# Reordering the vector engine's later-group loop and running the late rank matmuls one group further ahead on the tensor engine

A Trainium2 kernel in raw Bass, reviewed for correctness before it was run.

## The reference

~~~python
import numpy as np
import jax
import jax.numpy as jnp
def _softmax(x, axis=-1):
    return jax.nn.softmax(x, axis=axis)
def _gelu(x):
    return jax.nn.gelu(x, approximate=True)
def _silu(x):
    return jax.nn.silu(x)
def _sigmoid(x):
    return jax.nn.sigmoid(x)
def _layernorm(x, axis=-1, eps=1e-05):
    m = jnp.mean(x, axis=axis, keepdims=True)
    v = jnp.var(x, axis=axis, keepdims=True)
    return (x - m) / jnp.sqrt(v + eps)
def _scatter_add(tgt, idx, src, axis=0):
    return tgt.at[idx].add(src)
def _segment_sum(src, seg, n):
    return jax.ops.segment_sum(src, seg, n)
kernel_name = 'mk_gps_d1_gnn_r32_65b0d6'
def setup_inputs(seed: int=0):
    np.random.seed(seed)
    _w = jnp.asarray
    def _rec_inputs():
        import jax
        import jax.numpy as jnp
        _gk = jax.random.key(seed)
        x = -0.0002117 + 1 * jax.random.normal(jax.random.fold_in(_gk, 1), (3125, 256), jnp.float32)
        _s = jax.random.randint(jax.random.fold_in(_gk, 2), (25000,), 0, 3125, jnp.int32)
        _d = jax.random.randint(jax.random.fold_in(_gk, 3), (25000,), 0, 3125, jnp.int32)
        _loop = jnp.arange(3125, dtype=jnp.int32)
        src = jnp.concatenate([_s, _d, _loop])
        dst = jnp.concatenate([_d, _s, _loop])
        _o = jnp.argsort(dst, stable=True)
        src = src[_o]
        dst = dst[_o]
        edge_weight = jax.random.uniform(jax.random.fold_in(_gk, 12), (53125,), jnp.float32, 0.0, 1)
        return (x, src, dst, edge_weight)
    x, src, dst, edge_weight = _rec_inputs()
    def _L0_gnn_setup():
        import jax, jax.numpy as jnp
        import numpy as np
        N_NODES = 3125
        N_EDGES = 100000
        D_IN = 256
        D_OUT = 256
        key = jax.random.key(seed)
        k1, k2, k3, k4, k5 = jax.random.split(key, 5)
        X = jax.random.normal(k1, (N_NODES, D_IN), dtype=jnp.float32)
        edge_row = jax.random.randint(k2, (N_EDGES,), 0, N_NODES, dtype=jnp.int32)
        edge_col = jax.random.randint(k3, (N_EDGES,), 0, N_NODES, dtype=jnp.int32)
        edge_val = jax.random.uniform(k4, (N_EDGES,), dtype=jnp.float32)
        W = jax.random.normal(k5, (D_OUT, D_IN), dtype=jnp.float32) * (6.0 / (D_IN + D_OUT)) ** 0.5
        b = jnp.zeros((D_OUT,), dtype=jnp.float32)
        return {'X': X, 'edge_row': edge_row, 'edge_col': edge_col, 'edge_val': edge_val, 'W': W, 'b': b}
    _L0_gnn_all = _L0_gnn_setup()
    _L0_gnn_in = {k: v for k, v in _L0_gnn_all.items() if k in ('W', 'b')}
    del _L0_gnn_all
    def _L0_mix_setup():
        import jax, jax.numpy as jnp
        import numpy as np
        N, F, C, H = (32, 128, 256, 8)
        D = C // H
        EPS_ATTN = 1e-06
        EPS_LN = 1e-05
        def layer_norm(x, g, b):
            mu = jnp.mean(x, axis=-1, keepdims=True)
            var = jnp.var(x, axis=-1, keepdims=True)
            return (x - mu) * jax.lax.rsqrt(var + EPS_LN) * g + b
        key = jax.random.key(seed)
        ks = jax.random.split(key, 8)
        s = 1.0 / np.sqrt(C)
        return {'x': jax.random.normal(ks[0], (N, F, C), jnp.float32), 'Wqkv': jax.random.uniform(ks[1], (3 * C, C), jnp.float32, -s, s), 'ln1_g': jnp.ones((C,), jnp.float32), 'ln1_b': jnp.zeros((C,), jnp.float32), 'W1': jax.random.uniform(ks[2], (C, C), jnp.float32, -s, s), 'b1': jax.random.uniform(ks[3], (C,), jnp.float32, -s, s), 'W2': jax.random.uniform(ks[4], (C, C), jnp.float32, -s, s), 'b2': jax.random.uniform(ks[5], (C,), jnp.float32, -s, s), 'ln2_g': jnp.ones((C,), jnp.float32), 'ln2_b': jnp.zeros((C,), jnp.float32)}
    _L0_mix_all = _L0_mix_setup()
    _L0_mix_in = {k: v for k, v in _L0_mix_all.items() if k in ('Wqkv', 'ln1_g', 'ln1_b', 'W1', 'b1', 'W2', 'b2', 'ln2_g', 'ln2_b')}
    del _L0_mix_all
    def _L0_ffn_setup():
        import math
        import jax, jax.numpy as jnp
        import numpy as np
        CAPACITY_FACTOR = 1.25
        TOP_K = 2
        LN_EPS = 1e-05
        def _layer_norm(x, gamma, beta):
            mu = jnp.mean(x, axis=-1, keepdims=True)
            var = jnp.var(x, axis=-1, keepdims=True)
            return (x - mu) * jax.lax.rsqrt(var + LN_EPS) * gamma + beta
        key = jax.random.key(seed)
        ks = jax.random.split(key, 4)
        B, S, D, F, E = (8, 128, 256, 512, 8)
        x = jax.random.normal(ks[0], (B, S, D), dtype=jnp.float32)
        Wr = jax.random.normal(ks[1], (D, E), dtype=jnp.float32) / np.sqrt(D)
        br = jnp.zeros((E,), jnp.float32)
        W1 = jax.random.normal(ks[2], (E, D, F), dtype=jnp.float32) / np.sqrt(D)
        b1 = jnp.zeros((E, F), jnp.float32)
        W2 = jax.random.normal(ks[3], (E, F, D), dtype=jnp.float32) / np.sqrt(F)
        b2 = jnp.zeros((E, D), jnp.float32)
        gamma = jnp.ones((D,), jnp.float32)
        beta = jnp.zeros((D,), jnp.float32)
        return {'x': x, 'Wr': Wr, 'br': br, 'W1': W1, 'b1': b1, 'W2': W2, 'b2': b2, 'gamma': gamma, 'beta': beta}
    _L0_ffn_all = _L0_ffn_setup()
    _L0_ffn_in = {k: v for k, v in _L0_ffn_all.items() if k in ('Wr', 'br', 'W1', 'b1', 'W2', 'b2', 'gamma', 'beta')}
    del _L0_ffn_all
    return {'x': x, 'src': src, 'dst': dst, 'edge_weight': edge_weight, 'L0_gnn_W': _L0_gnn_in['W'], 'L0_gnn_b': _L0_gnn_in['b'], 'L0_mix_Wqkv': _L0_mix_in['Wqkv'], 'L0_mix_ln1_g': _L0_mix_in['ln1_g'], 'L0_mix_ln1_b': _L0_mix_in['ln1_b'], 'L0_mix_W1': _L0_mix_in['W1'], 'L0_mix_b1': _L0_mix_in['b1'], 'L0_mix_W2': _L0_mix_in['W2'], 'L0_mix_b2': _L0_mix_in['b2'], 'L0_mix_ln2_g': _L0_mix_in['ln2_g'], 'L0_mix_ln2_b': _L0_mix_in['ln2_b'], 'L0_ffn_Wr': _L0_ffn_in['Wr'], 'L0_ffn_br': _L0_ffn_in['br'], 'L0_ffn_W1': _L0_ffn_in['W1'], 'L0_ffn_b1': _L0_ffn_in['b1'], 'L0_ffn_W2': _L0_ffn_in['W2'], 'L0_ffn_b2': _L0_ffn_in['b2'], 'L0_ffn_gamma': _L0_ffn_in['gamma'], 'L0_ffn_beta': _L0_ffn_in['beta']}
def reference(x, src, dst, edge_weight, L0_gnn_W, L0_gnn_b, L0_mix_Wqkv, L0_mix_ln1_g, L0_mix_ln1_b, L0_mix_W1, L0_mix_b1, L0_mix_W2, L0_mix_b2, L0_mix_ln2_g, L0_mix_ln2_b, L0_ffn_Wr, L0_ffn_br, L0_ffn_W1, L0_ffn_b1, L0_ffn_W2, L0_ffn_b2, L0_ffn_gamma, L0_ffn_beta):
    import jax
    import jax.numpy as jnp
    def _L0_gnn_ref(X, edge_row, edge_col, edge_val, W, b):
        import jax, jax.numpy as jnp
        import numpy as np
        N_NODES = 3125
        N_EDGES = 100000
        D_IN = 256
        D_OUT = 256
        msgs = edge_val[:, None] * X[edge_col]
        h = jax.ops.segment_sum(msgs, edge_row, num_segments=N_NODES)
        return h @ W.T + b
    def _L0_mix_ref(x, Wqkv, ln1_g, ln1_b, W1, b1, W2, b2, ln2_g, ln2_b):
        import jax, jax.numpy as jnp
        import numpy as np
        N, F, C, H = (32, 128, 256, 8)
        D = C // H
        EPS_ATTN = 1e-06
        EPS_LN = 1e-05
        def layer_norm(x, g, b):
            mu = jnp.mean(x, axis=-1, keepdims=True)
            var = jnp.var(x, axis=-1, keepdims=True)
            return (x - mu) * jax.lax.rsqrt(var + EPS_LN) * g + b
        n, f, c = x.shape
        qkv = jnp.einsum('nfc,oc->nfo', x, Wqkv)
        q, k, v = jnp.split(qkv, 3, axis=-1)
        q = q.reshape(n, f, H, D)
        k = k.reshape(n, f, H, D)
        v = v.reshape(n, f, H, D)
        q = jax.nn.elu(q) + 1.0
        k = jax.nn.elu(k) + 1.0
        kv = jnp.einsum('nshd,nshm->nhmd', k, v)
        ksum = jnp.sum(k, axis=1)
        z = 1.0 / (jnp.einsum('nlhd,nhd->nlh', q, ksum) + EPS_ATTN)
        t = jnp.einsum('nlhd,nhmd,nlh->nlhm', q, kv, z)
        t = t.reshape(n, f, c)
        x1 = layer_norm(t + x, ln1_g, ln1_b)
        h = jax.nn.gelu(jnp.einsum('nfc,oc->nfo', x1, W1) + b1, approximate=False)
        y = jnp.einsum('nfc,oc->nfo', h, W2) + b2
        return layer_norm(y + x1, ln2_g, ln2_b)
    def _L0_ffn_ref(x, Wr, br, W1, b1, W2, b2, gamma, beta):
        import math
        import jax, jax.numpy as jnp
        import numpy as np
        CAPACITY_FACTOR = 1.25
        TOP_K = 2
        LN_EPS = 1e-05
        def _layer_norm(x, gamma, beta):
            mu = jnp.mean(x, axis=-1, keepdims=True)
            var = jnp.var(x, axis=-1, keepdims=True)
            return (x - mu) * jax.lax.rsqrt(var + LN_EPS) * gamma + beta
        B, S, D = x.shape
        E = Wr.shape[1]
        N = B * S
        K = TOP_K
        logits = jnp.mean(x, axis=1) @ Wr + br
        routing_weights = jax.nn.softmax(logits, axis=-1)
        capacity = float(math.ceil(N * CAPACITY_FACTOR / E))
        expected_loads = routing_weights.sum(axis=0) * (N / B)
        scale = jnp.where(expected_loads > capacity, capacity / expected_loads, 1.0)
        routing_weights = jax.nn.softmax(routing_weights * scale, axis=-1)
        rw_tok = jnp.broadcast_to(routing_weights[:, None, :], (B, S, E)).reshape(N, E)
        top_w, top_i = jax.lax.top_k(rw_tok, K)
        top_w = jax.nn.softmax(top_w, axis=-1)
        xf = x.reshape(N, D)
        h = jax.nn.gelu(jnp.einsum('nd,edf->enf', xf, W1) + b1[:, None, :], approximate=False)
        y = jnp.einsum('enf,efd->end', h, W2) + b2[:, None, :]
        w_dense = jnp.zeros((N, E), x.dtype).at[jnp.arange(N)[:, None], top_i].add(top_w)
        out = jnp.einsum('ne,end->nd', w_dense, y).reshape(B, S, D)
        out = _layer_norm(out + x, gamma, beta)
        return out
    xn = _layernorm(x, axis=-1)
    x = x + _L0_gnn_ref(xn, src, dst, edge_weight, L0_gnn_W, L0_gnn_b) + _L0_mix_ref(xn[None], L0_mix_Wqkv, L0_mix_ln1_g, L0_mix_ln1_b, L0_mix_W1, L0_mix_b1, L0_mix_W2, L0_mix_b2, L0_mix_ln2_g, L0_mix_ln2_b)[0]
    x = x + _L0_ffn_ref(_layernorm(x, axis=-1)[None], L0_ffn_Wr, L0_ffn_br, L0_ffn_W1, L0_ffn_b1, L0_ffn_W2, L0_ffn_b2, L0_ffn_gamma, L0_ffn_beta)[0]
    return x
_drawn_inputs = setup_inputs
def setup_inputs(seed=0):
    import zlib
    import numpy as np
    out = dict(_drawn_inputs(seed))
    spreads = {'L0_gnn_b': (0.0, 0.362),
     'L0_mix_ln1_g': (1.0, 0.2),
     'L0_mix_ln1_b': (0.0, 0.374),
     'L0_mix_ln2_g': (1.0, 0.2),
     'L0_mix_ln2_b': (0.0, 0.389),
     'L0_ffn_br': (0.0, 0.1),
     'L0_ffn_b1': (0.0, 0.8),
     'L0_ffn_b2': (0.0, 0.702),
     'L0_ffn_gamma': (1.0, 0.2),
     'L0_ffn_beta': (0.0, 0.446)}
    factors = {'L0_mix_Wqkv': 8.0, 'L0_mix_b1': 24.791, 'L0_mix_b2': 7.294, 'L0_ffn_Wr': 8.0}
    for name, (base, spread) in spreads.items():
        noise = np.random.default_rng([zlib.crc32(name.encode()), seed]).standard_normal(out[name].shape)
        drawn = base * np.exp(spread * noise) if base else spread * noise
        out[name] = jnp.asarray(drawn.astype(out[name].dtype))
    for name, factor in factors.items():
        out[name] = (out[name] * factor).astype(out[name].dtype)
    return out
~~~

## The kernel before

This version passed the check below.

Parts that the change does not touch are left out, as marked.

~~~python
import concourse.bass as bass
from concourse import mybir
from contextlib import ExitStack, contextmanager
def gps_layer_program(nc, x, row, col, weight, gnn_wT, gnn_b, qkv_wT, ln1_g, ln1_b, mix_w1T, mix_b1,
                      mix_w2T, mix_b2, ln2_g, ln2_b, router_w, router_b, exp_w1, exp_b1, exp_w2, exp_b2,
                      ffn_g, ffn_b, out, xg_dram):
    f32, bf16, i32, u32 = mybir.dt.float32, mybir.dt.bfloat16, mybir.dt.int32, mybir.dt.uint32
    f32r = mybir.dt.float32r
    ALU, ACT, AX = mybir.AluOpType, mybir.ActivationFunctionType, mybir.AxisListType
    P = 128
    N, C = out.shape
    TILES = x.shape[0] // P
    PAIRS = TILES // 2
    LAST = N - (TILES - 1) * P
    H, HD = 8, C // 8
    HH = H // 2
    CC = C // P
    EPS_ATTN, EPS_LN = 1e-6, 1e-5
    NE, FF = exp_w1.shape[0], exp_w1.shape[2]
    FJ = FF // P
    TOPK = 2
    CAPACITY = float(-(-N * 5 // (4 * NE)))
    EK = row.shape[1]
    GC = 13
    NG = EK // GC
    LC = 64
    assert NG * GC == EK and NG % 4 == 0 and TILES + GC + (TILES * (P - 1)) // P <= LC
    GS = 4
    SETS = NG // GS
    CH = GS * GC
    QS4, CQ = SETS // 2, 2 * CH
    assert CQ <= P and CH <= P // 2 and QS4 * TILES <= 512 and 2 * SETS * TILES + 2 * TILES <= 512 and NG // 2 * TILES <= 512
    HAND = 6
    HANDS = 3
    RC = HANDS * HAND
    ROUNDS = 2 * PAIRS
    GA = NG // QS4
    COLS_A = GA * GC + TILES - 1
    COLS = COLS_A + (NG - GA) * GC + TILES - 1
    BIDS = -(-COLS // RC)
    HANDS_A = COLS_A // HAND
    PER = HAND // 2
    PAIRS_A = HANDS_A * PER
    LATER = NG - GA
    assert GA == 8 and GA == 2 * GS and COLS_A % 2 == 0 and COLS % 2 == 0 and COLS <= 512
    VE = P + HH
    NH = TOPK * FJ
    BLK = 2 * P
    UPS = 4
    NBLK = N // BLK
    EARLY = PAIRS // 2
    assert NBLK == PAIRS and NBLK % 2 == 0 and NH == 8
    ctx = ExitStack()
    with ctx:
        def sb(name, shape, dt=f32):
            return scope.enter_context(nc.sbuf_tensor(name, shape, dt))
        def sem(name):
            return ctx.enter_context(nc.semaphore(name))
        scope = ctx
        X = sb("X", [P, TILES * C])
        XN = sb("XN", [P, TILES * C])
        XS = sb("XS", [P, 2, C])
        ST = sb("ST", [P, TILES * 6])
        MV = sb("MV", [P, TILES, 2])
        SD = sb("SD", [P, TILES])
        RS = sb("RS", [P, TILES])
        NM = sb("NM", [P, TILES])
        ROWC = sb("ROWC", [P, 5, C])
# ... lines 69 to 80 left out
        RW = sb("RW", [P, CC, NE])
        RB = sb("RB", [1, NE])
# ... lines 83 to 85 left out
        XT = sb("XT", [P, CC, 2, P])
        XGS = sb("XGS", [P, 2, 2, C])
        QKVW = sb("QKVW", [P, CC, 3 * C])
        GW = sb("GW", [P, CC, C])
        L1G = sb("L1G", [P, CC])
        L1B = sb("L1B", [P, CC])
        GNB = sb("GNB", [P, C])
# ... lines 93 to 97 left out
        BID = sb("BID", [1, BIDS, -(-RC // 4) * 4], i32)
        VX = sb("VX", [P, 2, CC, VE])
        ARENA = sb("ARENA", [P, 8464])
# ... lines 101 to 110 left out
        EBIGF, EE_AT, LB, DCB = arena(0, EK), EK, arena(2016, NG, TILES), arena(2816, NG, TILES)
        EE = arena(EE_AT, 2 * SETS, GS, TILES)
        OIB, ASB, LHB = arena(0, 2, GC, P), arena(3328, 2, GC, P), arena(6656, 2, GC, LC)
        RING, SEL = arena(0, RC, C), arena(4608, 2 * HAND, P)
        SW, SLO = arena(6144, COLS), arena(6144 + COLS, COLS)
        SPI, SLI, SIX = (arena(6144 + k * COLS, COLS).bitcast(i32) for k in (2, 3, 4))
        assert EE_AT + 2 * NG * TILES <= 2016 and 6144 + 5 * COLS <= 8464 and RC * C <= 4608
        scope = ctx.enter_context(ExitStack())
        EROW = sb("EROW", [P, EK], i32)
        ECOL = sb("ECOL", [P, EK], i32)
        EW = sb("EW", [P, EK])
        EBI = sb("EBI", [P, EK], i32)
        EBF = sb("EBF", [P, EK], bf16)
        LANE = sb("LANE", [P, EK])
        LCOL = sb("LCOL", [P, EK])
        EPC = sb("EPC", [P, EK])
        ECOLF, EROWF = LCOL, LANE
        SLOT = sb("SLOT", [P, EK])
        SLOTI = EBI
        TMPI = sb("TMPI", [P, EK], i32)
        JMAP = sb("JMAP", [P, NG])
        JPAIR = sb("JPAIR", [P, NG // 2])
        OH = sb("OH", [P, TILES, EK], bf16)
        MT = sb("MT", [P, SETS, TILES, GC], bf16)
        SELJ = sb("SELJ", [P, GS, P], bf16)
        PRD = sb("PRD", [P, 2, TILES, GC])
        LHA = sb("LHA", [P, 2, GC, LC])
        OIA = sb("OIA", [P, 2, GC, P])
        GSW = sb("GSW", [P, 2, P])
        GSP = sb("GSP", [P, 2, P])
        OJ = sb("OJ", [P, 2, COLS])
        sort_scope = scope
        scope = ctx.enter_context(ExitStack())
        CNT = sb("CNT", [P, QS4, TILES], bf16)
        TRI = sb("TRI", [P, 6, P], bf16)
        PLACE = sb("PLACE", [P, GS, GC])
        MKF = sb("MKF", [P, GC])
        MK = sb("MK", [P, GC], bf16)
# ... lines 149 to 152 left out
        TCH = sb("TCH", [P, SETS, TILES])
        LINC = sb("LINC", [P, SETS, TILES])
        LOFF = sb("LOFF", [P, SETS, TILES])
        LREL = sb("LREL", [P, SETS, TILES])
        S0 = sb("S0", [P, SETS, TILES])
        S0I = sb("S0I", [P, SETS, TILES], i32)
        TP = sb("TP", [P, SETS, TILES], bf16)
        DC = sb("DC", [P, SETS, TILES])
        DD = sb("DD", [P, SETS, TILES])
        NBI = sb("NBI", [P, 2, TILES], i32)
        NBF = sb("NBF", [P, 2, TILES])
        CBI = sb("CBI", [P, 2, TILES])
        CB = sb("CB", [P, 2, TILES])
        CBD = sb("CBD", [P, 2, TILES])
        CBP = sb("CBP", [P, 2])
        CMP = sb("CMP", [P, COLS])
        scope.close()
        scope = sort_scope
        ASA = sb("ASA", [P, 2, GC, P])
        LD = sb("LD", [P, GC, P])
# ... lines 173 to 176 left out
        QT = sb("QT", [P, CC, TILES * P])
        NK = sb("NK", [P, 2, C])
        EXK = sb("EXK", [P, 2, C])
        KS = sb("KS", [P, 2, C])
        NQ = sb("NQ", [P, CC, 2 * P])
        QR = sb("QR", [P, CC, 2 * P])
        KR = sb("KR", [P, 2, C])
        EQ = sb("EQ", [P, CC, 2 * P])
        KVM = sb("KVM", [P, CC, VE])
        DEN = sb("DEN", [P, 2, H])
        RZ = sb("RZ", [P, 2, H])
        TX = sb("TX", [P, 2, C])
        TN = sb("TN", [P, 2, C])
# ... lines 190 to 194 left out
        HS = sb("HS", [P, CC, 2, P])
# ... lines 196 to 200 left out
        QH = sb("QH", [P, CC, TILES * P], f32r)
        QL = sb("QL", [P, CC, TILES * P], f32r)
        MEANR = sb("MEANR", [1, C])
        NMS = sb("NMS", [P, 1])
        MEAN = sb("MEAN", [P, CC])
        R = sb("R", [1, 12, NE])
        RI = sb("RI", [1, NE], u32)
        WB = sb("WB", [P, TOPK])
# ... lines 209 to 213 left out
        HF = sb("HF", [P, UPS, BLK])
        Y = sb("Y", [P, 2, C])
        YN = sb("YN", [P, 2, C])
        YO = sb("YO", [P, 2, C])
# ... lines 218 to 227 left out
        HFH = [HFH0, sb("HFH1", [P, NH, BLK], f32r)]
        HFL = [HFL0, sb("HFL1", [P, NH, BLK], f32r)]
        bank = [ctx.enter_context(nc.psum_tensor(f"bank{n}", [P, 512], f32)) for n in range(8)]
# ... lines 231 to 278 left out
        placed = [sem(f"placed{j}") for j in range(2)]
        lanes_ready = sem("lanes_ready")
        table_done = sem("table_done")
        slots_ready = sem("slots_ready")
# ... lines 283 to 350 left out
        WEIGHTS_IN = 16 * 12
# ... lines 352 to 356 left out
        X_PARTS = ((0, TILES // 2), (TILES // 2, TILES))
        BATCHES = ((0, 6), (6, 14), (14, 22), (22, TILES))
        AHEAD = 8
        EL_AFTER, LB_AFTER, ED_AFTER, BID_AFTER = 6, 8, 9, 12
        RANKS_PER_TILE = (2, 3)
        EARLY_RANKS = GA // 2
        W_PS = (NG - 4) * GC
        assert P + W_PS <= 512
        A_PAIRS, B_PAIRS = 6, 7
        B_FIRST = PAIRS_A + A_PAIRS * PAIRS
# ... lines 367 to 388 left out
        def upto(n):
            return PAIRS_A * n // LATER
        def span_of(G):
            return (0, COLS_A) if G < GA else (COLS_A, COLS)
# ... lines 393 to 468 left out
        def _(pool):
# ... lines 470 to 529 left out
            def group_columns(G):
# ... lines 531 to 534 left out
                made = pool.tensor_tensor(into[:, :, LC:2 * LC], lh, per_chunk(EPC, G, LC), ALU.mult)
                if G < GA and G % 2:
                    made = pool.tensor_tensor(into[:, :, 0:LC], lh, per_chunk(EW, G, LC), ALU.mult)
                made.then_inc(ap_ready, 1)
            def gather(c):
                r, at = divmod(c, RC)
                k = at % HAND
                if r and k % 2 == 0:
                    pair = (c - RC) // 2
                    pool.wait_ge(chunk_mm[pair % 2], pair // 2 + 1)
# ... lines 545 to 553 left out
            issued = 0
            for n in range(LATER):
                so_far = min(COLS_A, 2 * upto(n + 1) + 8)
                for c in range(issued, so_far):
                    gather(c)
                issued = so_far
                if n + 1 < LATER:
                    group_columns(GA + n + 1)
            for c in range(issued, COLS_A):
# ... lines 563 to 583 left out
        def _(act):
# ... lines 585 to 616 left out
            for t in range(TILES):
                xg_tile(t)
                if t == LB_AFTER:
                    for n in range(2):
                        act.wait_ge(el_done, n + 1)
                        act.copy(LB[:, n * NG // 2:(n + 1) * NG // 2, :],
                                 bank[6 + n][:, 0:NG // 2 * TILES].rearrange("p (g b) -> p g b", b=TILES)).then_inc(lb_ready, 1)
            xg_evacuate(TILES - 2)
            xg_evacuate(TILES - 1)
            chain = Chain(act, act_step)
            act.wait_ge(lanes_ready, 1)
            def lanes(G, last):
                if before(G) >= 0:
# ... lines 630 to 649 left out
            for n in range(LATER):
                G = GA + n
                if G % 4 == 0:
                    act.wait_ge(lanes_ready, G // 4)
                if n >= 2:
                    evacuate(G - 2)
                if G % 4 != 3:
                    lanes(G, last)
                    last = G
            evacuate(NG - 2)
            evacuate(NG - 1)
            for s in range(2):
                act.wait_ge(g_done[s], PAIRS + (s == 0))
# ... lines 663 to 772 left out
            def hidden(b, ns, width=BLK):
                par = b % 2
                for n in ns:
                    s = n % UPS
                    act.wait_ge(up_done, b * NH + (n + 1))
                    if b or n >= UPS:
                        act.wait_ge(hl_ready, b * NH + (n + 1 - UPS))
                    if n == 0 and b >= 2:
                        act.wait_ge(down_done[0], b - 1)
                        act.wait_ge(down_done[1], b - 1)
# ... lines 783 to 790 left out
        def _(dve):
            chain = Chain(dve, dve_step)
            V = nc.vector
# ... lines 794 to 882 left out
            def group_columns():
                half = NG // 2
                for n in range(2):
                    dve.wait_ge(lb_ready, n + 1)
# ... lines 887 to 907 left out
            def slot_rank(g):
# ... lines 909 to 916 left out
                for s in range(2):
                    dve.wait_ge(rank_read[s], g + 1)
                    chain.mark(V.tensor_reduce(SLOT[:, at(s)], PRD[:, s, :, :].rearrange("p b k -> p k b"), AX.X, ALU.add))
            def late_rank(q):
                n, G = EARLY_RANKS + q, GA + q
                at = slice(G * GC, (G + 1) * GC)
# ... lines 923 to 927 left out
                chain.mark(V.tensor_reduce(SLOT[:, at], PRD[:, G % 2, :, :].rearrange("p b k -> p k b"), AX.X, ALU.add))
            def slots_of(lo, hi):
                at = slice(lo * GC, hi * GC)
                chain.settle()
# ... lines 932 to 935 left out
                chain.mark(V.tensor_copy(LCOL[:, at], TMPI[:, at]))
                V.tensor_copy(LANE[:, at], SLOTI[:, at]).then_inc(lanes_ready, 1)
                chain.settle()
            def local_columns(G):
                of = before(G)
                if of >= 0:
# ... lines 942 to 944 left out
                V.tensor_tensor(buffer_of(LHA, LHB, G), per_row(LC), per_chunk(LCOL, G, LC), ALU.is_equal).then_inc(lh_ready, 1)
            def edge_lanes(G):
                if before(G) >= 0:
                    dve.wait_ge(grp_done, before(G) + 1)
                V.tensor_tensor(buffer_of(OIA, OIB, G), per_row(P), per_chunk(LANE, G, P), ALU.is_equal).then_inc(oi_ready[G % 4], 1)
            def edge_weights(G):
                at = G if G < NG - 4 else G - (NG - 4)
                if G == NG - 4:
                    dve.wait_ge(as_ready, weighed(G - 1))
                    chain.link(V.tensor_copy(ew_ps[:, 0:4 * GC], EW[:, W_PS:EK]))
                dve.wait_ge(lh_ready, G + 1)
                if before(G) >= 0:
                    dve.wait_ge(grp_done, before(G) + 1)
                V.tensor_tensor(buffer_of(ASA, ASB, G)[:, :, 0:LC], buffer_of(LHA, LHB, G), per_chunk(ew_ps, at, LC), ALU.mult).then_inc(as_ready, 1)
            def pair_columns(G):
                j, (lo, hi) = G // 2 % 2, span_of(G)
                dve.wait_ge(placed[j], G // 4)
                V.tensor_scalar(OJ[:, j, lo:hi], iota_c[:, lo:hi], JPAIR[:, G // 2:G // 2 + 1], None, ALU.is_equal).then_inc(oj_ready[j], 1)
            def table(n, lo, hi):
                at = slice(lo, hi)
                dve.wait_ge(table_done, n)
                chain.mark(V.tensor_copy(SW[:, at], bank[6][:, at]))
                chain.link(V.tensor_copy(SPI[:, at], bank[7][:, at]))
                chain.mark(V.tensor_scalar(SLI[:, at], SPI[:, at], P - 1, None, ALU.bitwise_and))
                V.tensor_scalar(SIX[:, at], SPI[:, at], 7, None, ALU.arith_shift_right).then_inc(slots_ready, 1)
                chain.settle()
                chain.link(V.tensor_copy(SLO[:, at], SLI[:, at]))
            for g in range(EARLY_RANKS):
                slot_rank(g)
            group_columns()
            column_buckets()
            chain.mark(V.tensor_copy(iota_ps, iota[:, :]))
            chain.mark(V.tensor_copy(ew_ps, EW[:, 0:W_PS]))
            dve.wait_ge(epc_ready, 1)
            slots_of(0, GA)
            dve.wait_ge(lanes_ready, 1)
            for G in range(4):
                local_columns(G)
                edge_lanes(G)
                if G % 2 == 0:
                    edge_weights(G)
            pair_columns(0)
            pair_columns(2)
            for G in range(4, GA):
                local_columns(G)
                if G % 2:
                    edge_lanes(G)
                else:
                    edge_weights(G)
                late_rank(G - 4)
            slots_of(GA, GA + 4)
            dve.wait_ge(lanes_ready, 2)
            pair_columns(4)
            pair_columns(6)
            local_columns(GA)
            edge_weights(GA)
            def targets(r, cols=RC):
                _, base = nc.values_load_multi_w_load_instructions(
                    BID[0:1, bass.ds(r, 1), 0:cols].rearrange("p a c -> p (a c)"), engines=[mybir.EngineType.DVE],
                    min_val=0, max_val=(TILES - 1) * C,
                    skip_runtime_bounds_check_because="BID counts the buckets whose first column is at or before the "
                    "column, less one: the first bucket starts at column 0, so it lies in 0 .. TILES - 1, times C")
                return base
            def select(t, k):
                at = bass.ds(t * HAND + k, 1)
                ins = V.tensor_scalar(SEL[:, t % 2 * HAND + k, :], iota[:, :], SLO[:, at], SW[:, at], ALU.is_equal, ALU.mult)
                if k == HAND - 1 or t * HAND + k == COLS - 1:
                    ins.then_inc(sel_ready, 1)
            def add(base, c):
                pair, half = divmod(c, 2)
                if half == 0:
                    dve.wait_ge(chunk_mm[pair % 2], pair // 2 + 1)
                if c:
                    dve.wait_ge(x_added, c)
                xt = X[:, bass.ds(base[c % RC], C)]
                V.tensor_tensor(xt, pair_bank(pair)[:, half * C:(half + 1) * C], xt, ALU.add).then_inc(x_added, 1)
            base = {}
            def columns(lo, hi):
                for c in range(2 * lo, 2 * hi):
                    t, k = divmod(c, HAND)
                    if c % RC == 0:
                        base[0] = targets(c // RC, min(RC, COLS - c))
                    add(base[0], c)
                    if c + 2 * HAND < (2 * PAIRS_A if hi <= PAIRS_A else COLS):
                        select(t + 2, k)
            def first_hands(t):
                for h in (t, t + 1):
                    for k in range(HAND):
                        select(h, k)
            table(1, 0, COLS_A)
            first_hands(0)
            dve.wait_ge(x_biased, TILES)
            for n in range(LATER):
                G = GA + n
                if n:
                    columns(upto(n - 1), upto(n))
                if n + 4 < LATER:
                    late_rank(n + 4)
                if G % 4 == 3 and G + 1 < NG:
                    slots_of(G + 1, G + 5)
                    dve.wait_ge(lanes_ready, G // 4 + 1)
                if G + 1 < NG:
                    local_columns(G + 1)
                    if (G + 1) % 4 == 3:
                        edge_lanes(G + 1)
                    edge_weights(G + 1)
                if G % 2:
                    pair_columns(G - 1)
            columns(upto(LATER - 1), upto(LATER))
            table(2, COLS_A, COLS)
            first_hands(HANDS_A)
            def a_feature(i, slots):
                m = len(slots)
                dve.wait_ge(ek_ready, i + 1)
                if i:
                    dve.wait_ge(kvacc_done, i)
                V.tensor_tensor(KS[:, 0:m, :], KR[:, 0:m, :], EXK[:, 0:m, :], ALU.add).then_inc(ks_ready, 1)
                n = len(slots) * P
                dve.wait_ge(eq_ready, i + 1)
                V.tensor_tensor(QT[:, :, toks(2 * i, n)], QR[:, :, 0:n], EQ[:, :, 0:n], ALU.add).then_inc(qt_ready, 1)
            for i in range(PAIRS):
                p = a_at(i)
                columns(p, p + 4)
                a_feature(i, (0, 1))
                columns(p + 4, p + A_PAIRS)
            p = b_at(0)
            columns(p, p + 2)
            a_feature(PAIRS, (0,))
            dve.wait_ge(kv_summed, 1)
            for c in range(CC):
                ins = V.tensor_tensor(KVM[:, c, :], bank[4][:, c * VE:(c + 1) * VE], hmask[:, :], ALU.mult)
                ins.then_inc(kvm_ready, 1)
            def links(steps, carried=False):
                for step in steps:
                    for op in step:
                        ins = op()
                    chain.mark(ins)
                    if carried and step is steps[-1]:
                        settle_for_aggr()
                    else:
                        chain.settle()
            def aggregate(m, slots, var):
                for s in slots:
                    ins = V.bn_aggr(MV2[:, m, s, :], ST2[:, m, s, :])
                ins.then_inc(var, 1)
            def b_attend(i, slots):
                per_s = lambda f: [lambda s=s: f(s) for s in slots]
                dve.wait_ge(t_done, i + 1)
                if i:
                    dve.wait_ge(x1_ready, i)
                ps = lambda s: bank[1 + s][:, 0:CC * VE].rearrange("p (c n) -> p c n", n=VE)
                links([
                    per_s(lambda s: V.tensor_scalar(DEN[:, s, :].rearrange("p (c h) -> p c h", c=CC), ps(s)[:, :, P:VE], EPS_ATTN, None, ALU.add)),
                    per_s(lambda s: V.reciprocal(RZ[:, s, :], DEN[:, s, :])),
                    [lambda s=s, c=c: V.tensor_tensor(
                        TX[:, s, c * P:(c + 1) * P].rearrange("p (h d) -> p h d", d=HD),
                        ps(s)[:, c, 0:P].rearrange("p (h d) -> p h d", d=HD),
                        RZ[:, s, c * HH:(c + 1) * HH].rearrange("p (h o) -> p h o", o=1).to_broadcast([P, HH, HD]), ALU.mult)
                        for s in slots for c in range(CC)],
                    per_s(lambda s: V.tensor_tensor(TX[:, s, :], TX[:, s, :], XN[:, tile(2 * i + s)], ALU.add)),
                    per_s(lambda s: V.bn_stats(ST2[:, 0, s, :], TX[:, s, :])),
                ], carried=True)
                aggregate(0, slots, var1)
            def b_x1(i, slots):
                n = len(slots)
                dve.wait_ge(sd1, i + 1)
                chain.link(V.reciprocal(RS2[:, 0, 0:n], SD2[:, 0, 0:n]))
                V.scalar_tensor_tensor(out=NM2[:, 0:n], in0=MV2[:, 0, 0:n, 0], scalar=-1.0, in1=RS2[:, 0, 0:n],
                                       op0=ALU.mult, op1=ALU.mult).then_inc(nm1, 1)
            def b_out(i, slots):
                dve.wait_ge(y_done, i + 1)
                links([[lambda s=s: V.bn_stats(ST2[:, 1, s, :], bank[3 + s][:, 0:C]) for s in slots]], carried=True)
                aggregate(1, slots, var2)
                dve.wait_ge(var2, i + 1)
                for s in slots:
                    ins = V.scalar_tensor_tensor(out=TN[:, s, :], in0=bank[3 + s][:, 0:C], scalar=MV2[:, 1, s, 0:1],
                                                 in1=L2G, op0=ALU.subtract, op1=ALU.mult)
                ins.then_inc(y_used, 1)
            def b_update(i, slots, p):
                n = len(slots)
                dve.wait_ge(sd2, i + 1)
                chain.link(V.reciprocal(RS2[:, 1, 0:n], SD2[:, 1, 0:n]))
                dve.wait_ge(x_added, 2 * p)
                dve.wait_ge(y_used, i + 1)
                for s in slots:
                    xt = X[:, tile(2 * i + s)]
                    ins = V.scalar_tensor_tensor(out=xt, in0=TN[:, s, :], scalar=RS2[:, 1, s:s + 1], in1=xt,
                                                 op0=ALU.mult, op1=ALU.add)
                chain.link(ins)
            columns(p + 2, p + 5)
            b_attend(0, (0, 1))
            columns(p + 5, p + 6)
            b_x1(0, (0, 1))
            columns(p + 6, p + B_PAIRS)
# ... lines 1139 to 1317 left out
        def _(pe):
            T = nc.tensor
# ... lines 1320 to 1369 left out
            def rank(g):
                pe.wait_ge(m_ready, 2 * g // GS + 1)
                for s in range(2):
                    G = 2 * g + s
# ... lines 1374 to 1378 left out
            def late_rank(q):
                G = GA + q
                pe.wait_ge(m_ready, G // GS + 1)
                pe.wait_ge(rank_read[1], EARLY_RANKS + q)
                ps = bank[5][:, 0:TILES * GC]
                T.matmul(ps, before_me[:, :], OH[:, :, G * GC:(G + 1) * GC], start=True, stop=False)
                T.matmul(ps, SELJ[:, G % GS, :], MT[:, G // GS, :, :], start=False, stop=True).then_inc(rank_done[1], 1)
            def spread(n, done):
                pe.wait_ge(ee_ready, n + 1)
                for half in range(2):
                    if n:
                        pe.wait_ge(lb_ready, half + 1)
                    T.matmul(bank[6 + half][:, 0:NG // 2 * TILES], ones[0:P // 2, :],
                             EE[0:P // 2, n * SETS + half * SETS // 2:n * SETS + (half + 1) * SETS // 2, :, :].rearrange("p s j b -> p (s j b)"),
                             start=True, stop=True).then_inc(done, 1)
            def bucket_of_columns():
                pe.wait_ge(bid_cmp, 2)
                pe.wait_ge(ed_read, 2)
                T.matmul(bank[6][0:1, 0:COLS], ones[0:TILES, 0:1], CMP[0:TILES, :], start=True, stop=True).then_inc(bid_sum, 1)
            pe.wait_ge(gw_in, 16)
            transpose_xn(0)
            transpose_xn(1)
            ranked = 0
            for t in range(TILES):
                xg_tile(t)
                if t == EL_AFTER:
                    spread(0, el_done)
                if t == ED_AFTER:
                    spread(1, ed_done)
                if t == BID_AFTER:
                    bucket_of_columns()
                while ranked < min(EARLY_RANKS, RANKS_PER_TILE[0] * (t + 1) // RANKS_PER_TILE[1]):
                    rank(ranked)
                    ranked += 1
            pe.wait_ge(bid_ready, 1)
            def group(G):
                of, s = before(G), turn(G)
                if G % 2 == 0 or G >= GA:
                    pe.wait_ge(as_ready, weighed(G))
                pe.wait_ge(ap_ready, G + 1)
                pe.wait_ge(oi_ready[G % 4], G // 4 + 1)
                if of >= 0:
                    pe.wait_ge(gs_ready[of // 2 % 2], moved(of))
                left, right = buffer_of(ASA, ASB, G), buffer_of(OIA, OIB, G)
                for k in range(GC):
                    ins = T.matmul(bank[s][:, 0:P], left[:, k, :], right[:, k, :], start=(k == 0), stop=(k == GC - 1))
                ins.then_inc(grp_done, 1)
            def place(G):
                j, (lo, hi) = G // 2 % 2, span_of(G)
                pe.wait_ge(gs_ready[j], moved(G + 1))
                pe.wait_ge(oj_ready[j], G // 4 + 1)
                T.matmul(bank[6][:, lo:hi], GSW[:, j, :], OJ[:, j, lo:hi], start=False, stop=False, skip_group_check=True)
                T.matmul(bank[7][:, lo:hi], GSP[:, j, :], OJ[:, j, lo:hi], start=False, stop=False, skip_group_check=True).then_inc(placed[j], 1)
            def open_table(lo, hi):
                for n in range(2):
                    T.matmul(bank[6 + n][:, lo:hi], zeros[:, :], iota_c[:, lo:hi], start=True, stop=False)
            def close_table(lo, hi):
                for n in range(2):
                    ins = T.matmul(bank[6 + n][:, lo:hi], zeros[:, :], iota_c[:, lo:hi], start=False, stop=True)
                ins.then_inc(table_done, 1)
            def pairs(lo, hi):
                for pair in range(lo, hi):
                    t, j = divmod(pair, PER)
                    r, h = divmod(t, HANDS)
                    if j == 0:
                        pe.wait_ge(sel_ready, t + 1)
                        pe.wait_ge(gathered[h], 16 * (r * HAND + min(HAND, COLS - t * HAND)))
                    if pair >= 2:
                        pe.wait_ge(x_added, 2 * (pair - 1))
                    for u in range(2):
                        k = 2 * j + u
                        ins = T.matmul(pair_bank(pair)[:, u * C:(u + 1) * C], SEL[:, t % 2 * HAND + k, :], RING[:, h * HAND + k, :],
                                       start=True, stop=True)
                    ins.then_inc(chunk_mm[pair % 2], 1)
            open_table(0, COLS_A)
            for n in range(2):
                pe.wait_ge(xg_evac[n], PAIRS + (n == 0))
            for G in range(GA):
                if G >= 4:
                    late_rank(G - 4)
                group(G)
                if G % 2 and G > 1:
                    place(G - 3)
            place(GA - 2)
            close_table(0, COLS_A)
            late_rank(4)
            pe.wait_ge(slots_ready, 1)
            open_table(COLS_A, COLS)
            for n in range(LATER):
                G = GA + n
                group(G)
                if n and G % 2 == 0:
                    place(G - 2)
                pairs(upto(n), upto(n + 1))
                if n + 5 < LATER:
                    late_rank(n + 5)
            place(NG - 2)
            close_table(COLS_A, COLS)
            pe.wait_ge(w_in, WEIGHTS_IN)
            pe.wait_ge(slots_ready, 2)
            pe.wait_ge(x_added, 2 * PAIRS_A)
            T.matmul(bank[4][:, 0:CC * VE], zeros[:, :], iota_c[:, 0:CC * VE], start=True, stop=False)
            def a_transpose(i, slots):
                if i:
                    pe.wait_ge(a_xt, i)
                for s in slots:
                    ins = transpose_tile(bank[0][:, s * C:(s + 1) * C], XN[:, tile(2 * i + s)])
                ins.then_inc(a_tp, 1)
            def a_project(i, slots):
                pe.wait_ge(a_xt, i + 1)
                if i:
                    pe.wait_ge(ks_ready, i)
                for s in slots:
                    for c in range(CC):
                        ins = T.matmul(bank[2 + s][:, :], XT[:, c, s, :], QKVW[:, c, C:3 * C], start=(c == 0), stop=(c == CC - 1))
                    ins.then_inc(kv_done[s], 1)
                if i:
                    pe.wait_ge(eq_ready, i)
                n = len(slots) * P
                for h in range(CC):
                    for c in range(CC):
                        ins = T.matmul(bank[5][:, h * 2 * P:h * 2 * P + n], QKVW[:, c, h * P:(h + 1) * P],
                                       XT[:, c, 0:len(slots), :], start=(c == 0), stop=(c == CC - 1))
                ins.then_inc(q_done, 1)
            def a_outer(i, slots, rows=P):
                pe.wait_ge(ks_ready, i + 1)
                for s in slots:
                    for c in range(CC):
                        ins = T.matmul(bank[4][:, c * VE:(c + 1) * VE], KS[0:rows, s, c * P:(c + 1) * P], VX[0:rows, s, c, :],
                                       start=False, stop=False, skip_group_check=True)
                ins.then_inc(kvacc_done, 1)
            for i in range(PAIRS):
                p = a_at(i)
                a_transpose(i, (0, 1))
                pairs(p, p + 2)
                a_project(i, (0, 1))
                pairs(p + 2, p + A_PAIRS)
                a_outer(i, (0, 1))
            p = b_at(0)
            a_transpose(PAIRS, (0,))
            pairs(p, p + 2)
            a_project(PAIRS, (0,))
            pairs(p + 2, p + 3)
            a_outer(PAIRS, (0,), LAST)
            T.matmul(bank[4][:, 0:CC * VE], zeros[:, :], iota_c[:, 0:CC * VE], start=False, stop=True).then_inc(kv_summed, 1)
            pairs(p + 3, p + 5)
            pe.wait_ge(kvm_ready, CC)
            pe.wait_ge(qt_ready, PAIRS + 1)
            def b_attend(i, slots):
                if i:
                    pe.wait_ge(var1, i)
                for s in slots:
                    for c in range(CC):
                        ins = T.matmul(bank[1 + s][:, c * VE:(c + 1) * VE], QT[:, c, toks(2 * i + s)], KVM[:, c, :], start=True, stop=True)
                ins.then_inc(t_done, 1)
            def b_transpose(i, slots):
                if i:
                    pe.wait_ge(x1t, i)
                pe.wait_ge(x1_ready, i + 1)
                for s in slots:
                    ins = transpose_tile(bank[0][:, s * C:(s + 1) * C], XS[:, s, :])
                ins.then_inc(x1tp, 1)
            def b_hidden(i, slots):
                n = len(slots) * P
                pe.wait_ge(x1t, i + 1)
                if i:
                    pe.wait_ge(hs_ready, i)
                for h in range(CC):
                    for c in range(CC):
                        ins = T.matmul(bank[5][:, h * 2 * P:h * 2 * P + n], W1[:, c, h * P:(h + 1) * P],
                                       XT[:, c, 0:len(slots), :], start=(c == 0), stop=(c == CC - 1))
                ins.then_inc(h_done, 1)
            def b_project(i, slots):
                pe.wait_ge(hs_ready, i + 1)
                if i:
                    pe.wait_ge(y_used, i)
                for s in slots:
                    for h in range(CC):
                        T.matmul(bank[3 + s][:, 0:C], HS[:, h, s, :], W2[:, h, :], start=(h == 0), stop=False)
                    for c in range(CC):
                        T.matmul(bank[3 + s][:, c * P:(c + 1) * P], XT[:, c, s, :], ident[:, :], start=False, stop=False, skip_group_check=True)
# ... lines 1560 to 1669 left out
def kernel(**inputs):
# ... lines 1671 to 1702 left out
    for name, a in laid.items():
        a = _np.ascontiguousarray(a)
        arrays[f"in_{name}"] = a
        args.append(nc.dram_tensor(f"in_{name}", a.shape, _mybir.dt.from_np(a.dtype), kind="ExternalInput").ap())
    f32 = _mybir.dt.float32
    args.append(nc.dram_tensor("out_0", (n, c), f32, kind="ExternalOutput").ap())
    args.append(nc.dram_tensor("xg_rows", (tiles * 128, c), f32, kind="Internal").ap())
# ... lines 1710 to 1713 left out
~~~

## The change

The loop over the later edge groups should keep the tensor engine supplied. For the next group, the vector engine now builds the local columns and weighted one-hots before it adds the gathered column pairs into `X`. Late ranks run one group further ahead on both engines. Slots for the next four groups are therefore ready one iteration earlier, and `local_columns(G + 1)` can open the loop body even when `G + 1` starts a new set of four.

~~~diff
--- before.py
+++ after.py
@@ -1032,25 +1032,26 @@
                     for k in range(HAND):
                         select(h, k)
             table(1, 0, COLS_A)
             first_hands(0)
+            late_rank(4)
             dve.wait_ge(x_biased, TILES)
             for n in range(LATER):
                 G = GA + n
+                if G + 1 < NG:
+                    local_columns(G + 1)
+                    edge_weights(G + 1)
                 if n:
                     columns(upto(n - 1), upto(n))
-                if n + 4 < LATER:
-                    late_rank(n + 4)
-                if G % 4 == 3 and G + 1 < NG:
-                    slots_of(G + 1, G + 5)
-                    dve.wait_ge(lanes_ready, G // 4 + 1)
-                if G + 1 < NG:
-                    local_columns(G + 1)
-                    if (G + 1) % 4 == 3:
-                        edge_lanes(G + 1)
-                    edge_weights(G + 1)
+                if G % 2 == 0 and G + 1 < NG and (G + 1) % 4 == 3:
+                    edge_lanes(G + 1)
                 if G % 2:
                     pair_columns(G - 1)
+                if n + 5 < LATER:
+                    late_rank(n + 5)
+                if G % 4 == 2 and G + 2 < NG:
+                    slots_of(G + 2, G + 6)
+                    dve.wait_ge(lanes_ready, (n + 2) // 4 + 2)
             columns(upto(LATER - 1), upto(LATER))
             table(2, COLS_A, COLS)
             first_hands(HANDS_A)
             def a_feature(i, slots):
@@ -1462,17 +1463,18 @@
             place(GA - 2)
             close_table(0, COLS_A)
             late_rank(4)
             pe.wait_ge(slots_ready, 1)
+            late_rank(5)
             open_table(COLS_A, COLS)
             for n in range(LATER):
                 G = GA + n
                 group(G)
                 if n and G % 2 == 0:
                     place(G - 2)
                 pairs(upto(n), upto(n + 1))
-                if n + 5 < LATER:
-                    late_rank(n + 5)
+                if n + 6 < LATER:
+                    late_rank(n + 6)
             place(NG - 2)
             close_table(COLS_A, COLS)
             pe.wait_ge(w_in, WEIGHTS_IN)
             pe.wait_ge(slots_ready, 2)
~~~

## The check

The check is the build for the chip, then a run in the instruction-level simulator with its race detector on. The run must end, and the outputs must be finite and agree with the reference within bounds. The ways it can end:

A. it passes
B. a data race: two accesses to the same memory (SBUF, PSUM or DRAM) that nothing orders, a PSUM bank conflict among them
C. a semaphore race: a wait that different increments can meet, or an increment or clear that is not ordered with a wait and can change what the wait sees
D. deadlock or hang: instructions wait on each other for ever, whether the build finds the cycle, the simulator stops, or the run times out
E. NaN or inf turns up in an output or on the way
F. wrong values: finite, but they differ from the reference by more than the check allows
G. a read of memory that was never written or still holds another tile's data, or an access out of bounds
H. the build refuses the kernel: no space, an operand or instruction that the hardware rules do not allow, or a check of the builder such as low-precision accumulation
I. the chip stops the program with an error

## The review, before the run

Sizes: `TILES` = 25, `EK` = 416, `NG` = 32, `GA` = 8, `LATER` = 24, `PAIRS_A` = 63. `upto` runs 0, 2, 5, 7, 10, 13, ..., so each trip has two or three pairs.

**Late ranks.** DVE runs `late_rank(4)` before the loop and `late_rank(n + 5)` for n = 0..18, giving q = 4..23 once each. PE runs 4, then 5 after `slots_ready`, then `late_rank(n + 6)` for n = 0..17, the same set in the same order. PE's rank q waits `rank_read[1]` >= 4 + q, which is DVE's read of q - 1. So `bank[5]` is never rewritten before it has been read. PE's early `late_rank(5)` needs DVE's `late_rank(4)`. That comes after `table(1)`, whose `table_done` and rank 4 matmul PE has already issued. No cycle.

**Slots before use.** `slots_of(G + 2, G + 6)` runs at G = 10, 14, 18, 22, 26. At G = 10 (n = 2) it needs ranks 4..7, and `late_rank(7)` stands just above it. Its opening `chain.settle()` covers the marked reduces. `local_columns(12)` runs at n = 3, after it. The wait `(n + 2) // 4 + 2` gives 3, 4, 5, 6, 7. The increments are 1 for groups 0..7, 2 for 8..11, then one per call, so the values match. ACT's `lanes_ready` >= `G // 4` at G = 12 is also 3 and is now met earlier. The column ranges written in `SLOT`, `TMPI`, `LCOL` and `LANE` are disjoint per call.

**Deadlock, the place of least trust.** `local_columns(G + 1)` and `edge_weights(G + 1)` now stand before `columns(upto(n - 1), upto(n))`.
- PE's third pair in trip n needs pair `upto(n)` added, which DVE does in trip n + 1. Where G + 2 is below `NG`, DVE must first pass `edge_weights(G + 2)`, which waits for `before(G + 2)`. In the later phase the B buffers lie in the arena under `RING`, `SEL` and the tables from `SW` to `SIX`, so only two A buffers remain and `before` is G. PE issues `group(G)` ahead of `pairs` in the same trip, so the wait is met.
- Pool's `group_columns(G)` comes after gathers up to column 2·`upto(n)` + 7. Those need PE pair `upto(n)` - 6 at most, finished by then.
- DVE's tail in trip n waits on `late_rank(n + 5)`, issued at the end of PE trip n - 1. The third pair of that PE trip needs an add that DVE trip n makes in `columns`, before this tail.
- `pair_columns(G - 1)` waits for `place(G - 5)`, long done. `place(G - 2)` on PE needs `pair_columns(G - 2)`, from DVE trip n - 1.
- PE's `late_rank(n + 6)` waits for DVE trip n, which needs only PE trips up to n - 1.

**Buffers.** `LHA` and `ASA` keep their waits inside the helper functions. `edge_weights` still waits `lh_ready` and `grp_done`, so its new position removes no ordering. `edge_lanes` runs for G + 1 = 11, 15, ..., 31, the same set, and still precedes PE's `group(G + 1)`, which waits `oi_ready[3]`. The orders of increments of `lh_ready`, `as_ready`, `oi_ready[3]`, `lanes_ready` and `rank_done[1]` are unchanged.

**Refill of `ew_ps`.** At G = 28 the copy still waits `as_ready` for `weighed(27)`, from the previous trip, and is linked before use.

**PRD halves.** They alternate by `G % 2`. Consecutive ranks use different halves, and the reduce goes through the chain as in the early phase, where calls are just as close.

**Selectors and adds.** `SEL`, `RING` and `X` keep `chunk_mm`, `sel_ready`, `gathered` and `x_added`. The body of `columns` and its ranges are unchanged.

**Tail.** The last rank and the last `slots_of` move from n = 19 to n = 18. At n = 22 `edge_lanes(31)` still follows `columns`, and `group(31)` still consumes it. Later reuse of the sort memory meets no operation that escaped its guard.

**Numerics and build.** The operations, shapes and operands are the same. Only their order changes.

The left-out lines of `late_rank` and `local_columns` are the remaining uncertainty, though both were already called in similar neighbourhoods.

A 0.89, B 0.03, C 0.01, D 0.04, E 0.005, F 0.01, G 0.005, H 0.005, I 0.005.

Forecast: A

## The result

The version passed the check. It also gave the right result on a Trainium2 chip.

## An earlier try

An earlier version of this change deadlocked:

~~~text
DeadlockException: Deadlock detected!
simulate(): machine quiescent with 17 timeline(s) still parked — deadlock:
  core 0 I-10870: parked on DeviceAcquire { device: Engine { engine: PE, component: WAIT_STAGE }, role: OTHER, parts: DeviceParts { mask: 65535, mode: 0 } }
  core 0 I-10870: parked on SemWait { wait: SyncWait { sync_type: semaphore, id: 159, ant_name: Some("oj_ready0"), wait_mode: sem_ge_imm, wait_value: Some(2), wait_reg: None }, receive_overhead_ns: 29 }
  core 0 I-10871: parked on DeviceAcquire { device: Engine { engine: PE, component: WAIT_STAGE }, role: OTHER, parts: DeviceParts { mask: 65535, mode: 0 } }
  core 0 I-10873: parked on DeviceAcquire { device: Engine { engine: PE, component: WAIT_STAGE }, role: OTHER, parts: DeviceParts { mask: 65535, mode: 0 } }
  core 0 I-108: parked on SemWait { wait: SyncWait { sync_type: semaphore, id: 165, ant_name: Some("slots_ready"), wait_mode: sem_ge_imm, wait_value: Some(2), wait_reg: None }, receive_overhead_ns: 0 }
  core 0 I-2450: parked on SemWait { wait: SyncWait { sync_type: semaphore, id: 156, ant_name: Some("grp_done"), wait_mode: sem_ge_imm, wait_value: Some(9), wait_reg: None }, receive_overhead_ns: 4 }
[cut]
~~~

From that version to this one:

~~~diff
--- before.py
+++ after.py
@@ -988,19 +988,18 @@
             for G in range(4, GA):
                 local_columns(G)
                 if G % 2:
                     edge_lanes(G)
                 else:
                     edge_weights(G)
                 late_rank(G - 4)
             slots_of(GA, GA + 4)
             dve.wait_ge(lanes_ready, 2)
-            late_rank(4)
             pair_columns(4)
             pair_columns(6)
             local_columns(GA)
             edge_weights(GA)
             def targets(r, cols=RC):
                 _, base = nc.values_load_multi_w_load_instructions(
                     BID[0:1, bass.ds(r, 1), 0:cols].rearrange("p a c -> p (a c)"), engines=[mybir.EngineType.DVE],
                     min_val=0, max_val=(TILES - 1) * C,
                     skip_runtime_bounds_check_because="BID counts the buckets whose first column is at or before the "
@@ -1028,34 +1027,36 @@
                     add(base[0], c)
                     if c + 2 * HAND < (2 * PAIRS_A if hi <= PAIRS_A else COLS):
                         select(t + 2, k)
             def first_hands(t):
                 for h in (t, t + 1):
                     for k in range(HAND):
                         select(h, k)
             table(1, 0, COLS_A)
             first_hands(0)
+            late_rank(4)
             dve.wait_ge(x_biased, TILES)
             for n in range(LATER):
                 G = GA + n
                 if G + 1 < NG:
                     local_columns(G + 1)
                     edge_weights(G + 1)
                 if n:
                     columns(upto(n - 1), upto(n))
                 if G % 2 == 0 and G + 1 < NG and (G + 1) % 4 == 3:
                     edge_lanes(G + 1)
                 if G % 2:
                     pair_columns(G - 1)
                 if n + 5 < LATER:
                     late_rank(n + 5)
                 if G % 4 == 2 and G + 2 < NG:
                     slots_of(G + 2, G + 6)
+                    dve.wait_ge(lanes_ready, (n + 2) // 4 + 2)
             columns(upto(LATER - 1), upto(LATER))
             table(2, COLS_A, COLS)
             first_hands(HANDS_A)
             def a_feature(i, slots):
                 m = len(slots)
                 dve.wait_ge(ek_ready, i + 1)
                 if i:
                     dve.wait_ge(kvacc_done, i)
                 V.tensor_tensor(KS[:, 0:m, :], KR[:, 0:m, :], EXK[:, 0:m, :], ALU.add).then_inc(ks_ready, 1)
@@ -1456,20 +1457,20 @@
             for G in range(GA):
                 if G >= 4:
                     late_rank(G - 4)
                 group(G)
                 if G % 2 and G > 1:
                     place(G - 3)
             place(GA - 2)
             close_table(0, COLS_A)
             late_rank(4)
+            pe.wait_ge(slots_ready, 1)
             late_rank(5)
-            pe.wait_ge(slots_ready, 1)
             open_table(COLS_A, COLS)
             for n in range(LATER):
                 G = GA + n
                 group(G)
                 if n and G % 2 == 0:
                     place(G - 2)
                 pairs(upto(n), upto(n + 1))
                 if n + 6 < LATER:
                     late_rank(n + 6)
~~~

## Which parts matter

Each of these was run through the same check:

- the change without its part at lines 1036 to 1036 (from `dve.wait_ge(x_biased, TILES)`) of the kernel before: deadlocked ("DeadlockException: Deadlock detected! / simulate(): machine quiescent with 19 timeline(s) still parked — deadlock: /   core 0 I-10885: parked on DeviceAcquire { device: Engine { engine: PE, component: WAIT_STAGE }, role: OTHER, parts: DeviceParts { mask: 65535, mode: 0 } }")
- the change without its part at lines 1039 to 1053 (from `if n:`) of the kernel before: failed with a data race ("PsumBankConflict: PSUM bank conflict (core 0): DVE READ(bank5) and the earlier PE WRITE(bank5) both use PSUM bank 5, partitions 0-31, and nothing orders them: the earlier instruction is PE instruction #369 and engine DVE is only synchronized with PE instructions through #367. Two engines may not access one 2048-byte PSUM bank within the same 32-partition quadrant at the same time, reads included and whether or not their bytes overlap (here partitions 0-127 on PE and 0-127 on DVE): the bank is one single-ported RAM per partition and the hardware does not ")
- the change without its part at lines 1466 to 1466 (from `open_table(COLS_A, COLS)`) of the kernel before: deadlocked ("DeadlockException: Deadlock detected! / simulate(): machine quiescent with 11 timeline(s) still parked — deadlock: /   core 0 I-108: parked on SemWait { wait: SyncWait { sync_type: semaphore, id: 165, ant_name: Some("slots_ready"), wait_mode: sem_ge_imm, wait_value: Some(2), wait_reg: None }, receive_overhead_ns: 0 }")

## Why

**Why DVE's `late_rank(4)` stands where it does.** The earlier try decides this. There DVE ran `late_rank(4)` directly after `dve.wait_ge(lanes_ready, 2)`, and `pair_columns(4)` and `pair_columns(6)` followed it.

PE's order is `place(4)` at G = 7, then `place(GA - 2)`, `close_table(0, COLS_A)` and `late_rank(4)`. `place(4)` has j = 0 and waits `oj_ready[0]` >= 4 // 4 + 1 = 2. That is the printed park on `oj_ready0`, value 2.

The increment comes from DVE's `pair_columns(4)`, which stood behind DVE's `late_rank(4)`. That rank needs a matmul PE issues only after `place(4)`, so each engine held what the other wanted. DVE's own wait is in the cut lines of log and code, so its side is read from the order.

Now `late_rank(4)` follows `pair_columns(4)`, `pair_columns(6)` and `table(1, 0, COLS_A)`. DVE has by then produced everything PE needs from it to reach its own rank 4.

**Each rank exactly once.** PE's rank q waits `rank_read[1]` >= 4 + q, which means DVE has read rank q − 1 out of `bank[5]`. DVE runs rank 4, then 5..23 (`n + 5 < LATER`, n = 0..18). PE runs 4, 5, then 6..23 (`n + 6 < LATER`, n = 0..17). The part runs break this in three ways:
- Without DVE's `late_rank(4)`, `rank_read[1]` stays at 8. PE's `late_rank(5)` wants 9, and DVE's first loop rank wants PE's rank 5. That run deadlocked.
- Without PE's `late_rank(5)`, PE's rank 6 wants 10, while DVE still waits for a rank 5 that is never issued. That run deadlocked.
- With the old loop body kept, DVE reads rank 4 before the loop and again at n = 0 through `late_rank(n + 4)`. The first read already lets PE write rank 5 into `bank[5]`, and the second read has no order against it. The run reported that conflict on bank 5.

**Ranks stay after `columns`.** DVE's `late_rank(n + 5)` uses a matmul that, for n >= 1, PE issues at the end of trip n − 1, after that trip's `pairs`. In a three-pair trip the last pair waits for pair `upto(n - 1)` to be added. DVE adds it in `columns` of trip n, ahead of the rank. A rank placed before `columns` would close a cycle (not run).

**`edge_weights(G + 1)` before `columns`.** In a three-pair PE trip n other than the final one, the last pair waits for an add in DVE trip n + 1. That add now stands behind `edge_weights(G + 2)`, where G + 2 is below `NG`. With two buffers it waits for `group(G)`, which PE issues before `pairs` in the same trip. With one buffer it would wait for `group(G + 1)`, behind the stalled pair (not run). `before` is left out, so the depth of two is inferred from the shapes of `LHA` and `ASA`.

**Slots.** At G = 10 (n = 2), `late_rank(7)` precedes `slots_of(12, 16)`, and the wait is (2 + 2) // 4 + 2 = 3, the third increment of `lanes_ready`. The last is n = 18, value 7. The wait covers `LANE`, whose write carries `lanes_ready` rather than a chain mark.

**Not settled.** The new `lanes_ready` wait and the move of PE's `slots_ready` wait before `late_rank(5)` were never left out alone. The code order shows no cycle that needs the latter. The loop body was removed only as a whole, so its single reorderings are supported by reading and by the passing run.

## On a chip

This version also gave the right result on a Trainium2 chip, as the result states, so correctness there is shown for that run. Nothing shown gives a time on the chip, so whether the tensor engine is better fed stays open. For the bank 5 conflict, the Trainium skill's page "PSUM — Partial Sum Buffer" says the chip neither arbitrates nor stalls: where the two accesses meet in time, the run ends with an error status, and colliding reads mostly get wrong data.

## The review in hindsight

The forecast was right. The deciding step was the late-rank count: "giving q = 4..23 once each", tied to `rank_read[1]` >= 4 + q. All three part runs broke exactly that agreement. The tracing of PE's third pair against `edge_weights(G + 2)` also closed the riskiest new ordering in the loop.

One step was thin. The review cleared DVE's `late_rank(4)` with "That comes after `table(1)`, whose `table_done` and rank 4 matmul PE has already issued." On PE, `close_table` stands before `late_rank(4)`, so `table_done` does not show that rank 4 has been issued. What makes the place safe is that PE can reach it: `place(4)` and `place(6)` need `pair_columns(4)` and `pair_columns(6)`, and DVE runs both earlier. The review never listed those two, and the earlier try deadlocked over the first of them.

"Issued at the end of PE trip n - 1" also does not fit n = 0, where rank 5 comes from PE's call before the loop.

## What to carry to other kernels

When a call is moved out of a loop or run one trip ahead, list its indices on both engines, prologue included. One index missing on either side deadlocked here, and one index consumed twice left the producer's next write to a PSUM bank with no order against the second read. For a consumer moved earlier, walk back through everything its producer's engine must pass first, and check that whatever of it depends on the consumer's engine, directly or through a third engine, is supplied before the new position. In a loop whose trip sizes vary, trace the longest trip.
